# Software-pipelined two-layer graph attention kernel in raw Bass: the TensorE wait on layer-0 outputs ahead of the feature transposes

A Trainium2 kernel in raw Bass, reviewed for correctness before it was run.

## The reference

~~~python
import numpy as np
import jax
import jax.numpy as jnp
def _softmax(x, axis=-1):
    return jax.nn.softmax(x, axis=axis)
def _gelu(x):
    return jax.nn.gelu(x, approximate=True)
def _silu(x):
    return jax.nn.silu(x)
def _sigmoid(x):
    return jax.nn.sigmoid(x)
def _layernorm(x, axis=-1, eps=1e-05):
    m = jnp.mean(x, axis=axis, keepdims=True)
    v = jnp.var(x, axis=axis, keepdims=True)
    return (x - m) / jnp.sqrt(v + eps)
def _scatter_add(tgt, idx, src, axis=0):
    return tgt.at[idx].add(src)
def _segment_sum(src, seg, n):
    return jax.ops.segment_sum(src, seg, n)
kernel_name = 'mk_adj_resnorm_d1_adj_r2_7db58c'
def setup_inputs(seed: int=0):
    np.random.seed(seed)
    _w = jnp.asarray
    def _rec_inputs():
        import jax
        import jax.numpy as jnp
        _gk = jax.random.key(seed)
        x = -0.0004039 + 1 * jax.random.normal(jax.random.fold_in(_gk, 1), (64, 128, 384), jnp.float32)
        _w = (1.0 + jnp.arange(128, dtype=jnp.float32)) ** (-0.5)
        _w = _w / _w.mean()
        _pij = jnp.clip(0.015625 * _w[:, None] * _w[None, :], 0.0, 1.0)
        _a = jax.random.uniform(jax.random.fold_in(_gk, 2), (64, 128, 128)) < _pij
        _af = _a.astype(jnp.float32)
        adj = _af
        return (x, adj)
    x, adj = _rec_inputs()
    def _L0_gnn_setup():
        import jax, jax.numpy as jnp
        import numpy as np
        B, S, H, L = (32, 256, 384, 2)
        def _layer_norm(z, a, b, eps=0.001):
            mu = jnp.mean(z, axis=-1, keepdims=True)
            sigma = jnp.std(z, axis=-1, keepdims=True, ddof=1)
            return (z - mu) / (sigma + eps) * a + b
        key = jax.random.key(seed)
        ks = jax.random.split(key, 6)
        hidden_state = jax.random.normal(ks[0], (B, S, H), dtype=jnp.float32)
        adjacency_matrix = (jax.random.uniform(ks[1], (B, S, S)) < 0.2).astype(jnp.float32)
        W_left = 0.05 * jax.random.normal(ks[2], (L, H, H), dtype=jnp.float32)
        W_right = 0.05 * jax.random.normal(ks[3], (L, H, H), dtype=jnp.float32)
        W_lin = 0.05 * jax.random.normal(ks[4], (L, H, H), dtype=jnp.float32)
        b_lin = jnp.zeros((L, H), dtype=jnp.float32)
        ln_a = jnp.ones((L, H), dtype=jnp.float32)
        ln_b = jnp.zeros((L, H), dtype=jnp.float32)
        return {'hidden_state': hidden_state, 'adjacency_matrix': adjacency_matrix, 'W_left': W_left, 'W_right': W_right, 'W_lin': W_lin, 'b_lin': b_lin, 'ln_a': ln_a, 'ln_b': ln_b}
    _L0_gnn_all = _L0_gnn_setup()
    _L0_gnn_in = {k: v for k, v in _L0_gnn_all.items() if k in ('W_left', 'W_right', 'W_lin', 'b_lin', 'ln_a', 'ln_b')}
    del _L0_gnn_all
    return {'x': x, 'adj': adj, 'L0_gnn_W_left': _L0_gnn_in['W_left'], 'L0_gnn_W_right': _L0_gnn_in['W_right'], 'L0_gnn_W_lin': _L0_gnn_in['W_lin'], 'L0_gnn_b_lin': _L0_gnn_in['b_lin'], 'L0_gnn_ln_a': _L0_gnn_in['ln_a'], 'L0_gnn_ln_b': _L0_gnn_in['ln_b']}
def reference(x, adj, L0_gnn_W_left, L0_gnn_W_right, L0_gnn_W_lin, L0_gnn_b_lin, L0_gnn_ln_a, L0_gnn_ln_b):
    import jax
    import jax.numpy as jnp
    def _L0_gnn_ref(hidden_state, adjacency_matrix, W_left, W_right, W_lin, b_lin, ln_a, ln_b):
        import jax, jax.numpy as jnp
        import numpy as np
        B, S, H, L = (32, 256, 384, 2)
        def _layer_norm(z, a, b, eps=0.001):
            mu = jnp.mean(z, axis=-1, keepdims=True)
            sigma = jnp.std(z, axis=-1, keepdims=True, ddof=1)
            return (z - mu) / (sigma + eps) * a + b
        temper = float(np.sqrt(H))
        adj = adjacency_matrix
        adj_tri = jnp.triu(adj, k=1)
        diag_mask = jnp.triu(adj, k=0) - adj_tri
        h = hidden_state
        for l in range(L):
            m_left = jnp.einsum('bsh,oh->bso', h, W_left[l])
            m_right = jnp.einsum('bsh,oh->bso', h, W_right[l])
            u_left = jnp.einsum('bih,bjh->bij', h, m_left) / temper
            u_right = jnp.einsum('bih,bjh->bij', h, m_right) / temper
            u = u_left * adj_tri + u_left * diag_mask + u_right * jnp.swapaxes(adj_tri, 1, 2)
            delta_exp_u = jnp.exp(u) * adj
            attention = delta_exp_u / (jnp.sum(delta_exp_u, axis=2, keepdims=True) + 1e-10)
            h_lin = jnp.einsum('bsh,oh->bso', h, W_lin[l]) + b_lin[l]
            ctx = jnp.matmul(attention, h_lin)
            h = jax.nn.relu(_layer_norm(ctx, ln_a[l], ln_b[l]))
        return h
    x = _layernorm(x + _L0_gnn_ref(x, adj, L0_gnn_W_left, L0_gnn_W_right, L0_gnn_W_lin, L0_gnn_b_lin, L0_gnn_ln_a, L0_gnn_ln_b), axis=-1)
    return x
_drawn_inputs = setup_inputs
def setup_inputs(seed=0):
    import zlib
    import numpy as np
    out = dict(_drawn_inputs(seed))
    spreads = {'L0_gnn_b_lin': (0.0, 0.1), 'L0_gnn_ln_a': (1.0, 0.2), 'L0_gnn_ln_b': (0.0, 0.1)}
    factors = {}
    for name, (base, spread) in spreads.items():
        noise = np.random.default_rng([zlib.crc32(name.encode()), seed]).standard_normal(out[name].shape)
        drawn = base * np.exp(spread * noise) if base else spread * noise
        out[name] = jnp.asarray(drawn.astype(out[name].dtype))
    for name, factor in factors.items():
        out[name] = (out[name] * factor).astype(out[name].dtype)
    return out
~~~

## The kernel before

This version failed with a data race:

~~~text
RaceCondition: Single-core race (core 0)
WRITE(h1) without proper synchronization with prior op READ(h1) which is PE instruction #4531, but this WRITE is only synchronized with PE instructions through #4512.
Prior Instruction I-2160 :  PE Matmult wait:S[tile_drained]>=353 out=[dt.float32@tile1_set:[[512, 128], [1, 128]]] in=[dt.float32@identity_set:[[128, 128], [1, 128]], dt.float32@h1_set:[[1536, 128], [1, 128]]] start_tensor_calc=True stop_tensor_calc=True is_transpose=True tile_size=(128, 128) tile_position=(0, 0) 
Current Instruction I-4482 :  PL TensorTensor wait:S[gained_done]>=30 out=[dt.float32@h1_set:[[1536, 128], [1, 1536]]] in=[dt.float32@z_set:[[1536, 128], [1, 1536]], dt.float32@offset_set:[[768, 128], [0, 4], [1, 384]]] op=AluOpType.add  update:S[h_done]++1
~~~

~~~python
from contextlib import ExitStack
import concourse.bass as bass
from concourse import mybir
F32 = mybir.dt.float32
F32R = mybir.dt.float32r
ALU = mybir.AluOpType
ACT = mybir.ActivationFunctionType
AX = mybir.AxisListType
B, S, H, L = 64, 128, 384, 2
P = 128
G = 512 // S
NG = B // G
HC = H // P
TOK = G * S
TEMPER = float(H) ** 0.5
LN_EPS = 1e-3
SUM_EPS = 1e-10
OUT_EPS = 1e-5
M_TILES = 2 * HC
UNIT_TILES = M_TILES + G
LEFT, RIGHT, LIN = range(3)
DMA = 16
class Slot:
    def __init__(self, n, tile0, layer=None, prev_layer=None, prev_mask=None, transposes=None,
                 mask_group=None, mask_buf=None, split_group=None, final=None, final_buf=None,
                 prev_second=None, parity=0):
        self.n = n
        self.at = n if isinstance(n, int) else None
        self.tile0 = tile0
        self.layer = layer
        self.prev_layer = prev_layer
        self.prev_mask = prev_mask
        self.prev_second = prev_second
        self.transposes = transposes
        self.mask_group = mask_group
        self.mask_buf = mask_buf
        self.split_group = split_group
        self.final = final
        self.final_buf = final_buf
        self.parity = parity
PAIR_TILES = 2 * UNIT_TILES + HC
def odd_slot(k, k_parity, first=False):
    return Slot(2 * k + 1, PAIR_TILES * k + UNIT_TILES, layer=0,
                prev_layer=0 if first else 1, prev_mask=0 if first else 1 - k_parity,
                prev_second=None if first else k - 1, transposes=k,
                mask_group=k + 1, mask_buf=1 - k_parity, parity=1)
def even_slot(k, k_parity, first=False, last=False):
    return Slot(2 * k + 2, PAIR_TILES * k + 2 * UNIT_TILES + HC, layer=1,
                prev_layer=0, prev_mask=1 - k_parity,
                transposes=k + 1 if last else None,
                split_group=None if last else k + 2,
                final=None if first else k - 1, final_buf=None if first else 1 - k_parity,
                parity=0)
PAIRS = NG - 1
LOOPS = (PAIRS - 3) // 2
assert PAIRS - 1 - 2 * LOOPS == 2
def head_slots():
    return [Slot(0, 0, layer=0, split_group=1, parity=0),
            odd_slot(0, 0, first=True), even_slot(0, 0, first=True)]
def loop_slots(r):
    return [odd_slot(2 * r + 1, 1), even_slot(2 * r + 1, 1),
            odd_slot(2 * r + 2, 0), even_slot(2 * r + 2, 0)]
def tail_slots():
    k = PAIRS - 2
    n = 2 * PAIRS + 1
    return [odd_slot(k, k % 2), even_slot(k, k % 2),
            odd_slot(k + 1, (k + 1) % 2), even_slot(k + 1, (k + 1) % 2, last=True),
            Slot(n, PAIR_TILES * PAIRS + UNIT_TILES + HC, layer=1, prev_layer=1,
                 prev_mask=(NG - 2) % 2, prev_second=NG - 2, parity=n % 2),
            Slot(n + 1, None, prev_layer=1, prev_mask=(NG - 1) % 2, prev_second=NG - 1,
                 final=NG - 2, final_buf=(NG - 2) % 2, parity=(n + 1) % 2),
            Slot(n + 2, None, final=NG - 1, final_buf=(NG - 1) % 2, parity=(n + 2) % 2)]
def drained_before(slot, t):
    return slot.tile0 + (t - 2 if t >= 3 else (0, -2, -1)[t])
def build(nc, x_tok, x_feat, adj_pair, w_feat, b_lin, ln_a, ln_b, identity_in, triangles_in, out):
    ctx = ExitStack()
    with ctx:
        def sb(name, shape, dt=F32):
            return ctx.enter_context(nc.sbuf_tensor(name, shape, dt))
        def psum(name, shape):
            return ctx.enter_context(nc.psum_tensor(name, shape, F32))
        def sem(name):
            return ctx.enter_context(nc.semaphore(name))
        identity = sb("identity", [P, S])
        triangles = sb("triangles", [P, 2, S])
        bias = sb("bias", [P, L, H])
        gain = sb("gain", [P, L, H])
        offset = sb("offset", [P, L, H])
        half = sb("half", [P, G])
        minus_half = sb("minus_half", [P, G])
        unbiased = sb("unbiased", [P, G])
        out_eps = sb("out_eps", [P, G])
        w_hi = sb("w_hi", [P, L, 3, HC, H], F32R)
        w_lo = sb("w_lo", [P, L, 3, HC, H], F32R)
        x_in = sb("x_in", [P, HC, TOK])
        adj = [sb(f"adj{i}", [P, 2, G, S]) for i in range(2)]
        gate = [sb(f"gate{i}", [P, 2, G, S]) for i in range(2)]
        residual = [sb(f"residual{i}", [P, G, H]) for i in range(2)]
        ht_hi = [sb(f"ht_hi{i}", [P, HC, TOK], F32R) for i in range(2)]
        ht_lo = [sb(f"ht_lo{i}", [P, HC, TOK], F32R) for i in range(2)]
        m_hi = sb("m_hi", [P, HC, 2, TOK], F32R)
        m_lo = sb("m_lo", [P, HC, 2, TOK], F32R)
        hlin = sb("hlin", [P, 2, H])
        hlin_hi = sb("hlin_hi", [P, G, H], F32R)
        hlin_lo = sb("hlin_lo", [P, G, H], F32R)
        gated = sb("gated", [P, 2, G, S])
        score = sb("score", [P, G, S])
        expd = sb("expd", [P, G, S])
        delta = sb("delta", [P, G, S])
        att_hi = sb("att_hi", [P, TOK], F32R)
        att_lo = sb("att_lo", [P, TOK], F32R)
        row_sum = sb("row_sum", [P, G])
        row_den = sb("row_den", [P, G])
        row_scale = sb("row_scale", [P, G])
        z = sb("z", [P, G, H])
        stats = sb("stats", [P, G, 6])
        moments = sb("moments", [P, G, 2])
        variance = sb("variance", [P, G])
        sigma = sb("sigma", [P, G])
        ln_den = sb("ln_den", [P, G])
        ln_scale = sb("ln_scale", [P, G])
        ln_shift = sb("ln_shift", [P, G])
        h1 = sb("h1", [P, G, H])
        h2 = sb("h2", [P, G, H])
        out_stats = sb("out_stats", [P, G, 6])
        out_moments = sb("out_moments", [P, G, 2])
        out_var = sb("out_var", [P, G])
        out_scale = sb("out_scale", [P, G])
        result = sb("result", [P, G, H])
        raw_w = [[b[:].rearrange("p b h -> p (b h)")[:, 0:HC * H].rearrange("p (c o) -> p c o", c=HC)
                  for b in bufs] for bufs in ((z, h1, h2), (residual[0], residual[1], result))]
        tile = [psum(f"tile{i}", [P, TOK]) for i in range(3)]
        u_bank = [psum(f"u_bank{i}", [P, 2, 2, S]) for i in range(2)]
        att_bank = psum("att_bank", [P, TOK])
        c_bank = [psum(f"c_bank{i}", [P, H]) for i in range(2)]
        w_in = [[sem(f"w_in{l}{k}") for k in range(3)] for l in range(L)]
        consts_in = sem("consts_in")
        x_landed = sem("x_landed")
        adj_landed = sem("adj_landed")
        residual_landed = sem("residual_landed")
        stored = sem("stored")
        tile_full = sem("tile_full")
        u_full = sem("u_full")
        att_full = sem("att_full")
        c_full = sem("c_full")
        w_hi_done = sem("w_hi_done")
        m_hi_done = sem("m_hi_done")
        hlin_hi_done = sem("hlin_hi_done")
        ht_hi_done = sem("ht_hi_done")
        exp_done = sem("exp_done")
        att_hi_done = sem("att_hi_done")
        z_done = sem("z_done")
        norm_done = sem("norm_done")
        tile_drained = sem("tile_drained")
        w_lo0_done = sem("w_lo0_done")
        x_hi_done = sem("x_hi_done")
        gated_done = sem("gated_done")
        row_sum_done = sem("row_sum_done")
        row_den_done = sem("row_den_done")
        row_scale_done = sem("row_scale_done")
        att_lo_done = sem("att_lo_done")
        stats_done = sem("stats_done")
        moments_done = sem("moments_done")
        ln_den_done = sem("ln_den_done")
        ln_scale_done = sem("ln_scale_done")
        ln_shift_done = sem("ln_shift_done")
        summed_done = sem("summed_done")
        out_stats_done = sem("out_stats_done")
        out_moments_done = sem("out_moments_done")
        result_done = sem("result_done")
        scalars_set = sem("scalars_set")
        w_lo1_done = sem("w_lo1_done")
        x_lo_done = sem("x_lo_done")
        gate_done = sem("gate_done")
        score_done = sem("score_done")
        delta_done = sem("delta_done")
        hlin_lo_done = sem("hlin_lo_done")
        variance_done = sem("variance_done")
        sigma_done = sem("sigma_done")
        gained_done = sem("gained_done")
        h_done = sem("h_done")
        out_var_done = sem("out_var_done")
        out_scale_done = sem("out_scale_done")
        block = ctx.enter_context(nc.Block())
        def chunk(b):
            return slice(b * S, (b + 1) * S)
        @block.sync
        def _(sp):
            sp.dma_start(raw_w[0][LEFT], w_feat[0, LEFT]).then_inc(w_in[0][LEFT], DMA)
            sp.dma_start(x_in[:], x_feat[0]).then_inc(x_landed, DMA)
            sp.dma_start(raw_w[0][RIGHT], w_feat[0, RIGHT]).then_inc(w_in[0][RIGHT], DMA)
            sp.dma_start(raw_w[0][LIN], w_feat[0, LIN]).then_inc(w_in[0][LIN], DMA)
            sp.dma_start(identity[:], identity_in).then_inc(consts_in, DMA)
            sp.dma_start(triangles[:], triangles_in).then_inc(consts_in, DMA)
            sp.dma_start(bias[:], b_lin.partition_broadcast(P)).then_inc(consts_in, DMA)
            sp.dma_start(gain[:], ln_a.partition_broadcast(P)).then_inc(consts_in, DMA)
            sp.dma_start(offset[:], ln_b.partition_broadcast(P)).then_inc(consts_in, DMA)
            sp.dma_start(adj[0][:], adj_pair[0]).then_inc(adj_landed, DMA)
            for kind in range(3):
                sp.dma_start(raw_w[1][kind], w_feat[1, kind]).then_inc(w_in[1][kind], DMA)
            sp.wait_ge(x_lo_done, 1)
            sp.dma_start(x_in[:], x_feat[1]).then_inc(x_landed, DMA)
            sp.wait_ge(adj_landed, DMA)
            sp.dma_start(adj[1][:], adj_pair[1]).then_inc(adj_landed, DMA)
            def load_x(k):
                sp.wait_ge(x_lo_done, k + 2)
                sp.dma_start(x_in[:], x_feat[k + 2]).then_inc(x_landed, DMA)
            def load_adj(k, k_parity):
                sp.wait_ge(delta_done, 2 * k + 1)
                sp.dma_start(adj[1 - k_parity][:], adj_pair[k + 1]).then_inc(adj_landed, DMA)
            def load_residual(k, k_parity):
                sp.dma_start(residual[k_parity][:], x_tok[k]).then_inc(residual_landed, DMA)
            def store(g):
                sp.wait_ge(result_done, g + 1)
                sp.dma_start(out[g], result[:]).then_inc(stored, DMA)
            load_x(0)
            sp.wait_ge(w_lo1_done, 3)
            load_residual(0, 0)
            def pair(k, k_parity):
                load_x(k)
                load_adj(k, k_parity)
                load_residual(k, k_parity)
                store(k - 1)
            with sp.Fori(0, LOOPS) as r:
                pair(2 * r + 1, 1)
                pair(2 * r + 2, 0)
            k = PAIRS - 2
            pair(k, k % 2)
            k = PAIRS - 1
            load_adj(k, k % 2)
            load_residual(k, k % 2)
            store(k - 1)
            load_residual(NG - 1, (NG - 1) % 2)
            store(NG - 2)
            store(NG - 1)
            sp.wait_ge(stored, DMA * NG)
        @block.tensor
        def _(pe):
            def passes(dst, lhs_hi, lhs_lo, rhs_hi, rhs_lo, first, last):
                nc.tensor.matmul(dst, lhs_hi, rhs_hi, start=first, stop=False)
                nc.tensor.matmul(dst, lhs_hi, rhs_lo, start=False, stop=False)
                return nc.tensor.matmul(dst, lhs_lo, rhs_hi, start=False, stop=last)
            def project_tile(s, t):
                side, oc = t // HC, t % HC
                hi, lo = ht_hi[s.parity], ht_lo[s.parity]
                for hc in range(HC):
                    last = passes(tile[t % 3][:],
                                  w_hi[:, s.layer, side, hc, chunk(oc)],
                                  w_lo[:, s.layer, side, hc, chunk(oc)],
                                  hi[:, hc, :], lo[:, hc, :], hc == 0, hc == HC - 1)
                return last
            def slot(s):
                if s.layer is not None:
                    if s.at == 0:
                        pe.wait_ge(x_lo_done, 1)
                        for t in range(M_TILES):
                            if t % HC == 0:
                                pe.wait_ge(w_lo0_done, t // HC + 1)
                            if t >= 3:
                                pe.wait_ge(tile_drained, drained_before(s, t))
                            project_tile(s, t).then_inc(tile_full, 1)
                        pe.wait_ge(w_lo0_done, 3)
                    else:
                        if s.layer == 0:
                            pe.wait_ge(x_lo_done, s.mask_group + 1)
                        elif s.at == 2:
                            pe.wait_ge(w_lo1_done, 3)
                        for t in range(HC):
                            pe.wait_ge(tile_drained, drained_before(s, t))
                            project_tile(s, t).then_inc(tile_full, 1)
                if s.prev_layer is not None:
                    pe.wait_ge(delta_done, s.n)
                    if s.at == 1:
                        pe.wait_ge(consts_in, 5 * DMA)
                    else:
                        pe.wait_ge(att_lo_done, s.n - 1)
                    for b in range(G):
                        last = nc.tensor.transpose(att_bank[:, chunk(b)], delta[:, b, :], identity[:])
                    last.then_inc(att_full, 1)
                if s.layer is not None and s.at != 0:
                    for t in range(HC, M_TILES):
                        pe.wait_ge(tile_drained, drained_before(s, t))
                        project_tile(s, t).then_inc(tile_full, 1)
                if s.prev_layer is not None:
                    pe.wait_ge(att_lo_done, s.n)
                    pe.wait_ge(hlin_lo_done, G * s.n)
                    for b in range(G):
                        if s.at != 1 or b >= 2:
                            pe.wait_ge(z_done, G * (s.n - 1) + b - 1)
                        passes(c_bank[b % 2][:], att_hi[:, chunk(b)], att_lo[:, chunk(b)],
                               hlin_hi[:, b, :], hlin_lo[:, b, :], True, True).then_inc(c_full, 1)
                if s.layer is None:
                    return
                hi, lo = ht_hi[s.parity], ht_lo[s.parity]
                for b in range(G):
                    t = M_TILES + b
                    pe.wait_ge(tile_drained, drained_before(s, t))
                    for hc in range(HC):
                        last = passes(tile[t % 3][:, 0:H], hi[:, hc, chunk(b)], lo[:, hc, chunk(b)],
                                      w_hi[:, s.layer, LIN, hc, :], w_lo[:, s.layer, LIN, hc, :],
                                      hc == 0, hc == HC - 1)
                    last.then_inc(tile_full, 1)
                if s.transposes is not None:
                    pe.wait_ge(h_done, 1 if s.at == 1 else s.n - 1)
                    for hc in range(HC):
                        t = UNIT_TILES + hc
                        pe.wait_ge(tile_drained, drained_before(s, t))
                        for b in range(G):
                            last = nc.tensor.transpose(tile[t % 3][:, chunk(b)], h1[:, b, chunk(hc)],
                                                       identity[:])
                        last.then_inc(tile_full, 1)
                pe.wait_ge(tile_drained, s.tile0 + M_TILES)
                for b in range(G):
                    if b % 2 == 0 and s.at != 0:
                        pe.wait_ge(gated_done, 2 * (s.n - 1) + b // 2 + 1)
                    for hc in range(HC):
                        last = passes(u_bank[b // 2][:, b % 2, :, :], hi[:, hc, chunk(b)], lo[:, hc, chunk(b)],
                                      m_hi[:, hc, :, chunk(b)], m_lo[:, hc, :, chunk(b)],
                                      hc == 0, hc == HC - 1)
                    if b % 2 == 1:
                        last.then_inc(u_full, 1)
            for s in head_slots():
                slot(s)
            with pe.Fori(0, LOOPS) as r:
                for s in loop_slots(r):
                    slot(s)
            for s in tail_slots():
                slot(s)
        @block.scalar
        def _(act):
            def split_weights(layer):
                for kind in range(3):
                    act.wait_ge(w_in[layer][kind], DMA)
                    nc.scalar.activation(w_hi[:, layer, kind], raw_w[layer][kind], ACT.Copy)\
                      .then_inc(w_hi_done, 1)
            def slot(s):
                if s.prev_layer is not None:
                    act.wait_ge(score_done, s.n)
                    nc.scalar.activation(expd[:], score[:], ACT.Exp, scale=1.0 / TEMPER)\
                      .then_inc(exp_done, 1)
                if s.layer is not None:
                    for t in range(HC):
                        act.wait_ge(tile_full, s.tile0 + t + 1)
                        nc.scalar.activation(m_hi[:, t % HC, t // HC, :], tile[t % 3][:], ACT.Copy)\
                          .then_inc(m_hi_done, 1)
                if s.prev_layer is not None:
                    act.wait_ge(att_full, s.n)
                    nc.scalar.activation(att_hi[:], att_bank[:], ACT.Copy).then_inc(att_hi_done, 1)
                if s.layer is not None:
                    for t in range(HC, M_TILES):
                        act.wait_ge(tile_full, s.tile0 + t + 1)
                        nc.scalar.activation(m_hi[:, t % HC, t // HC, :], tile[t % 3][:], ACT.Copy)\
                          .then_inc(m_hi_done, 1)
                if s.prev_layer is not None:
                    act.wait_ge(row_scale_done, s.n)
                    if s.at != 1:
                        act.wait_ge(h_done, s.n - 1)
                    for b in range(G):
                        act.wait_ge(c_full, G * (s.n - 1) + b + 1)
                        nc.scalar.activation(z[:, b, :], c_bank[b % 2][:], ACT.Copy,
                                             scale=row_scale[:, b:b + 1]).then_inc(z_done, 1)
                def hlin_high(b):
                    act.wait_ge(tile_drained, s.tile0 + M_TILES + b + 1)
                    nc.scalar.activation(hlin_hi[:, b, :], hlin[:, b % 2, :], ACT.Copy)\
                      .then_inc(hlin_hi_done, 1)
                if s.layer is not None:
                    hlin_high(0)
                    hlin_high(1)
                if s.prev_layer is not None:
                    act.wait_ge(ln_shift_done, s.n)
                    for b in range(G):
                        last = nc.scalar.activation(z[:, b, :], z[:, b, :], ACT.Identity,
                                                    bias=ln_shift[:, b:b + 1], scale=ln_scale[:, b:b + 1])
                    last.then_inc(norm_done, 1)
                if s.layer is not None:
                    hlin_high(2)
                    hlin_high(3)
                if s.transposes is not None:
                    for hc in range(HC):
                        act.wait_ge(tile_full, s.tile0 + UNIT_TILES + hc + 1)
                        nc.scalar.activation(ht_hi[1 - s.parity][:, hc, :], tile[(UNIT_TILES + hc) % 3][:],
                                             ACT.Relu).then_inc(ht_hi_done, 1)
            split_weights(0)
            head = head_slots()
            slot(head[0])
            split_weights(1)
            for s in head[1:]:
                slot(s)
            with act.Fori(0, LOOPS) as r:
                for s in loop_slots(r):
                    slot(s)
            for s in tail_slots():
                slot(s)
        @block.vector
        def _(dve):
            def split_x(s, group, buf):
                dve.wait_ge(x_landed, DMA * (group + 1))
                nc.vector.tensor_copy(ht_hi[buf][:], x_in[:]).then_inc(x_hi_done, 1)
            def m_low(s, t):
                dve.wait_ge(m_hi_done, M_TILES * s.n + t + 1)
                nc.vector.tensor_tensor(m_lo[:, t % HC, t // HC, :], tile[t % 3][:],
                                        m_hi[:, t % HC, t // HC, :].bitcast(F32), ALU.subtract)\
                  .then_inc(tile_drained, 1)
            def slot(s):
                prev, unit, final = s.prev_layer is not None, s.layer is not None, s.final is not None
                if prev:
                    for k in range(2):
                        dve.wait_ge(u_full, 2 * (s.n - 1) + k + 1)
                        nc.vector.tensor_tensor(
                            gated[:, :, 2 * k:2 * k + 2, :],
                            u_bank[k][:].rearrange("p b s j -> p s b j"),
                            gate[s.prev_mask][:, :, 2 * k:2 * k + 2, :], ALU.mult).then_inc(gated_done, 1)
                if unit:
                    m_low(s, 0)
                if s.split_group is not None:
                    split_x(s, s.split_group, 1 - s.parity)
                if unit:
                    m_low(s, 1)
                if prev:
                    dve.wait_ge(delta_done, s.n)
                    nc.vector.reduce_sum(row_sum[:], delta[:], AX.X).then_inc(row_sum_done, 1)
                    dve.wait_ge(row_sum_done, s.n)
                    nc.vector.tensor_scalar(row_den[:], row_sum[:], SUM_EPS, None, ALU.add)\
                      .then_inc(row_den_done, 1)
                    dve.wait_ge(row_den_done, s.n)
                    nc.vector.reciprocal(row_scale[:], row_den[:]).then_inc(row_scale_done, 1)
                if final:
                    dve.wait_ge(residual_landed, DMA * (s.final + 1))
                    dve.wait_ge(h_done, s.n - 1)
                    res = residual[s.final_buf]
                    nc.vector.scalar_tensor_tensor(out=res[:], in0=h2[:], scalar=0.0, in1=res[:],
                                                   op0=ALU.max, op1=ALU.add).then_inc(summed_done, 1)
                if unit:
                    m_low(s, 2)
                if prev:
                    dve.wait_ge(att_hi_done, s.n)
                    nc.vector.tensor_tensor(att_lo[:], att_bank[:], att_hi[:].bitcast(F32), ALU.subtract)\
                      .then_inc(att_lo_done, 1)
                if final:
                    dve.wait_ge(summed_done, s.final + 1)
                    for b in range(G):
                        last = nc.vector.bn_stats(out_stats[:, b, :], res[:, b, :])
                    last.then_inc(out_stats_done, 1)
                    dve.wait_ge(out_stats_done, s.final + 1)
                if unit:
                    m_low(s, 3)
                if final:
                    for b in range(G):
                        last = nc.vector.bn_aggr(out_moments[:, b, :], out_stats[:, b, :])
                    last.then_inc(out_moments_done, 1)
                if unit:
                    m_low(s, 4)
                    m_low(s, 5)
                if final:
                    dve.wait_ge(out_scale_done, s.final + 1)
                    dve.wait_ge(stored, DMA * s.final)
                    for b in range(G):
                        last = nc.vector.tensor_scalar(result[:, b, :], res[:, b, :],
                                                       out_moments[:, b, 0:1], out_scale[:, b:b + 1],
                                                       ALU.subtract, ALU.mult)
                    last.then_inc(result_done, 1)
                if prev:
                    for b in range(G):
                        dve.wait_ge(z_done, G * (s.n - 1) + b + 1)
                        nc.vector.bn_stats(stats[:, b, :], z[:, b, :]).then_inc(stats_done, 1)
                    dve.wait_ge(stats_done, G * s.n)
                def hlin_bias(b):
                    dve.wait_ge(tile_full, s.tile0 + M_TILES + b + 1)
                    if s.at != 0 or b >= 2:
                        dve.wait_ge(hlin_lo_done, G * s.n + b - 1)
                    nc.vector.tensor_tensor(hlin[:, b % 2, :], tile[(M_TILES + b) % 3][:, 0:H],
                                            bias[:, s.layer, :], ALU.add).then_inc(tile_drained, 1)
                if unit:
                    if s.at == 0:
                        dve.wait_ge(consts_in, 5 * DMA)
                    hlin_bias(0)
                if prev:
                    for b in range(G):
                        last = nc.vector.bn_aggr(moments[:, b, :], stats[:, b, :])
                    last.then_inc(moments_done, 1)
                    dve.wait_ge(sigma_done, s.n)
                    nc.vector.tensor_scalar(ln_den[:], sigma[:], LN_EPS, None, ALU.add)\
                      .then_inc(ln_den_done, 1)
                    dve.wait_ge(ln_den_done, s.n)
                    nc.vector.reciprocal(ln_scale[:], ln_den[:]).then_inc(ln_scale_done, 1)
                    dve.wait_ge(ln_scale_done, s.n)
                    nc.vector.scalar_tensor_tensor(out=ln_shift[:], in0=moments[:, :, 0], scalar=-1.0,
                                                   in1=ln_scale[:], op0=ALU.mult, op1=ALU.mult)\
                      .then_inc(ln_shift_done, 1)
                if unit:
                    hlin_bias(1)
                    hlin_bias(2)
                    hlin_bias(3)
                if s.transposes is not None:
                    for hc in range(HC):
                        dve.wait_ge(ht_hi_done, HC * s.transposes + hc + 1)
                        nc.vector.scalar_tensor_tensor(
                            out=ht_lo[1 - s.parity][:, hc, :], in0=tile[(UNIT_TILES + hc) % 3][:], scalar=0.0,
                            in1=ht_hi[1 - s.parity][:, hc, :].bitcast(F32), op0=ALU.max, op1=ALU.subtract)\
                          .then_inc(tile_drained, 1)
            split_x(None, 0, 0)
            for kind in range(3):
                dve.wait_ge(w_hi_done, kind + 1)
                nc.vector.tensor_tensor(w_lo[:, 0, kind], raw_w[0][kind], w_hi[:, 0, kind].bitcast(F32),
                                        ALU.subtract).then_inc(w_lo0_done, 1)
            for s in head_slots():
                slot(s)
            with dve.Fori(0, LOOPS) as r:
                for s in loop_slots(r):
                    slot(s)
            for s in tail_slots():
                slot(s)
        @block.gpsimd
        def _(pool):
            def split_x(group, buf):
                pool.wait_ge(x_hi_done, group + 1)
                nc.gpsimd.tensor_tensor(ht_lo[buf][:], x_in[:], ht_hi[buf][:].bitcast(F32),
                                        ALU.subtract).then_inc(x_lo_done, 1)
            def mask(group, buf):
                pool.wait_ge(adj_landed, DMA * (group + 1))
                nc.gpsimd.tensor_tensor(gate[buf][:], adj[buf][:],
                                        triangles[:].unsqueeze(2).to_broadcast([P, 2, G, S]),
                                        ALU.mult).then_inc(gate_done, 1)
            def slot(s):
                prev, unit, final = s.prev_layer is not None, s.layer is not None, s.final is not None
                if prev:
                    pool.wait_ge(gated_done, 2 * s.n)
                    nc.gpsimd.tensor_tensor(score[:], gated[:, 0], gated[:, 1], ALU.add)\
                      .then_inc(score_done, 1)
                    pool.wait_ge(exp_done, s.n)
                    nc.gpsimd.tensor_tensor(delta[:], expd[:], adj[s.prev_mask][:, 0], ALU.mult)\
                      .then_inc(delta_done, 1)
                if s.split_group is not None:
                    split_x(s.split_group, 1 - s.parity)
                if s.mask_group is not None:
                    mask(s.mask_group, s.mask_buf)
                if final:
                    pool.wait_ge(out_moments_done, s.final + 1)
                    nc.gpsimd.tensor_tensor(out_var[:], out_moments[:, :, 1], out_eps[:], ALU.add)\
                      .then_inc(out_var_done, 1)
                    pool.wait_ge(out_var_done, s.final + 1)
                    nc.gpsimd.tensor_tensor(out_scale[:], out_var[:], minus_half[:], ALU.pow)\
                      .then_inc(out_scale_done, 1)
                if prev:
                    pool.wait_ge(moments_done, s.n)
                    nc.gpsimd.tensor_tensor(variance[:], moments[:, :, 1], unbiased[:], ALU.mult)\
                      .then_inc(variance_done, 1)
                    pool.wait_ge(variance_done, s.n)
                    nc.gpsimd.tensor_tensor(sigma[:], variance[:], half[:], ALU.pow)\
                      .then_inc(sigma_done, 1)
                def hlin_low(b):
                    pool.wait_ge(hlin_hi_done, G * s.n + b + 1)
                    nc.gpsimd.tensor_tensor(hlin_lo[:, b, :], hlin[:, b % 2, :],
                                            hlin_hi[:, b, :].bitcast(F32), ALU.subtract)\
                      .then_inc(hlin_lo_done, 1)
                if unit:
                    hlin_low(0)
                    hlin_low(1)
                if prev:
                    pool.wait_ge(norm_done, s.n)
                    wide = [P, G, H]
                    a = gain[:, s.prev_layer:s.prev_layer + 1, :].to_broadcast(wide)
                    nc.gpsimd.tensor_tensor(z[:], z[:], a, ALU.mult).then_inc(gained_done, 1)
                    pool.wait_ge(gained_done, s.n)
                    b_ = offset[:, s.prev_layer:s.prev_layer + 1, :].to_broadcast(wide)
                    if s.prev_layer == 1:
                        pool.wait_ge(summed_done, s.prev_second)
                    dst = h2 if s.prev_layer else h1
                    nc.gpsimd.tensor_tensor(dst[:], z[:], b_, ALU.add).then_inc(h_done, 1)
                if unit:
                    hlin_low(2)
                    hlin_low(3)
            for constant, value in ((half, 0.5), (minus_half, -0.5), (unbiased, H / (H - 1.0)),
                                    (out_eps, OUT_EPS)):
                nc.gpsimd.memset(constant[:], value).then_inc(scalars_set, 1)
            split_x(0, 0)
            pool.wait_ge(consts_in, 5 * DMA)
            mask(0, 0)
            pool.wait_ge(scalars_set, 4)
            head = head_slots()
            slot(head[0])
            for kind in range(3):
                pool.wait_ge(w_hi_done, 3 + kind + 1)
                nc.gpsimd.tensor_tensor(w_lo[:, 1, kind], raw_w[1][kind], w_hi[:, 1, kind].bitcast(F32),
                                        ALU.subtract).then_inc(w_lo1_done, 1)
            for s in head[1:]:
                slot(s)
            with pool.Fori(0, LOOPS) as r:
                for s in loop_slots(r):
                    slot(s)
            for s in tail_slots():
                slot(s)
def kernel(x, adj, L0_gnn_W_left, L0_gnn_W_right, L0_gnn_W_lin, L0_gnn_b_lin, L0_gnn_ln_a, L0_gnn_ln_b):
    import numpy as np
    import concourse.bacc as bacc
    from concourse.bass_utils import run_bass_kernel_spmd
    x, adj = np.asarray(x), np.asarray(adj)
    x_tok = x.reshape(NG, G, S, H).transpose(0, 2, 1, 3)
    x_feat = x.reshape(NG, G, S, HC, P).transpose(0, 4, 3, 1, 2).reshape(NG, P, HC, TOK)
    adj_tok = adj.reshape(NG, G, S, S).transpose(0, 2, 1, 3)
    adj_t = adj.reshape(NG, G, S, S).transpose(0, 3, 1, 2)
    w = np.stack([np.asarray(a) for a in (L0_gnn_W_left, L0_gnn_W_right, L0_gnn_W_lin)], axis=1)
    w_feat = w.reshape(L, 3, H, HC, P).transpose(0, 1, 4, 3, 2)
    arrays = {
        "x_tok": x_tok, "x_feat": x_feat, "adj_pair": np.stack([adj_tok, adj_t], axis=2),
        "w_feat": w_feat, "b_lin": L0_gnn_b_lin, "ln_a": L0_gnn_ln_a, "ln_b": L0_gnn_ln_b,
        "identity_in": np.eye(S, dtype=np.float32),
        "triangles_in": np.stack([np.triu(np.ones((S, S), np.float32)),
                                  np.tril(np.ones((S, S), np.float32), -1)], axis=1),
    }
    nc = bacc.Bacc("TRN2", target_bir_lowering=False, num_devices=1)
    in_map, args = {}, []
    for name, a in arrays.items():
        a = np.ascontiguousarray(a)
        in_map[name + "_dram"] = a
        args.append(nc.dram_tensor(name + "_dram", a.shape, F32, kind="ExternalInput").ap())
    out = nc.dram_tensor("out_dram", (NG, S, G, H), F32, kind="ExternalOutput").ap()
    build(nc, *args, out)
    r = run_bass_kernel_spmd(nc, [in_map], core_ids=[0])
    got = r.results[0]["out_dram"]
    return np.ascontiguousarray(got.transpose(0, 2, 1, 3).reshape(B, S, H))
~~~

## The change

The kernel pipelines 16 groups of four graphs through two GNN layers over 34 slots, with hand-written semaphores between five engines. In most slots that transpose `h1`, the data was written one slot earlier. In slot 1 and in the last even slot (`2 * PAIRS`) it is written in the same slot. The edit makes TensorE wait for `h_done` of the current slot in both of these cases.

~~~diff
--- before.py
+++ after.py
@@ -300,9 +300,9 @@
                                       w_hi[:, s.layer, LIN, hc, :], w_lo[:, s.layer, LIN, hc, :],
                                       hc == 0, hc == HC - 1)
                     last.then_inc(tile_full, 1)
                 if s.transposes is not None:
-                    pe.wait_ge(h_done, 1 if s.at == 1 else s.n - 1)
+                    pe.wait_ge(h_done, s.n if s.at in (1, 2 * PAIRS) else s.n - 1)
                     for hc in range(HC):
                         t = UNIT_TILES + hc
                         pe.wait_ge(tile_drained, drained_before(s, t))
                         for b in range(G):
~~~

## The check

The check is the build for the chip, then a run in the instruction-level simulator with its race detector on. The run must end, and the outputs must be finite and agree with the reference within bounds. The ways it can end:

A. it passes
B. a data race: two accesses to the same memory (SBUF, PSUM or DRAM) that nothing orders, a PSUM bank conflict among them
C. a semaphore race: a wait that different increments can meet, or an increment or clear that is not ordered with a wait and can change what the wait sees
D. deadlock or hang: instructions wait on each other for ever, whether the build finds the cycle, the simulator stops, or the run times out
E. NaN or inf turns up in an output or on the way
F. wrong values: finite, but they differ from the reference by more than the check allows
G. a read of memory that was never written or still holds another tile's data, or an access out of bounds
H. the build refuses the kernel: no space, an operand or instruction that the hardware rules do not allow, or a check of the builder such as low-precision accumulation
I. the chip stops the program with an error

## The review, before the run

**Slot arithmetic.** `NG` = 16, `PAIRS` = 15 and `LOOPS` = 6. The head is slots 0–2, the loop covers 3–26 and the tail 27–33. GpSimd adds one to `h_done` in every slot with a `prev_layer`, so slot n brings it to n.

**The changed wait.**
- An odd slot 2k+1 transposes group k, whose `h1` was written in slot 2k. `s.n - 1` is right there.
- Slot 1 writes and transposes group 0 in the same slot, so 1 is right.
- Slot 30 is `even_slot(14, 0, last=True)`. It has `prev_layer=0` for group 15 and `transposes=15`, so it needs `h_done` ≥ 30.
- `2 * PAIRS` is 30, and tail slots have a plain integer `n`, so `s.at` is 30 and the branch is taken.
- Loop slots have `s.at` None and keep `s.n - 1`.
- The reported race fits. Slot 30 has `tile0` = 23·14+23 = 345, and `drained_before` at t=10 gives 353, the value in the message.

**Deadlock from the longer wait.** `h_done` = 30 needs `norm_done`, and GpSimd's `hlin_low(0)` and `hlin_low(1)` come before it.
- Those two need `hlin_bias(0)` and `hlin_bias(1)`, fed by LIN tiles that TensorE issues before the wait.
- `ln_shift_done` needs `z_done` and `sigma_done`, which come from `c_full`, also issued earlier in slot 30.
- `hlin_bias(3)` waits for `hlin_lo_done` ≥ 122, reached by `hlin_low(1)`. `hlin_low(2)` and `hlin_low(3)` sit after `h_done` and are not needed.
- Besides waits for counts of slot 29, the only addition over slot 1 is `final=13`. It needs `h_done` ≥ 29, `residual_landed` ≥ 224 and `stored` ≥ 208, none of them behind the TensorE wait.
- No cycle.

**`h1` overwrite.** Slots 31 and 32 write `h2`, so nothing overwrites `h1` after slot 30. The slot-30 write follows `c_full` of slot 30, which TensorE issues after slot 29's transposes.

**`ht_hi[1]` and `ht_lo[1]` in slot 30.** These were last written by VectorE and GpSimd for group 15 and read by TensorE in slot 29. The new writes follow `tile_full` of slot 30, which follows those reads. Slot 1 does the same with buffer 0. `ht_hi_done` waits for 45+hc+1, after 15 earlier transposing slots of three each. Slot 31's t=0 waits for `tile_drained` ≥ 358 = 345+13, covering all of `ht_lo`.

**Slots 31–33, which the earlier failure may have hidden.**
- Slot lengths 10 and 13 are both 1 mod 3, so the tile-bank rotation and `drained_before` still match.
- Slot 32 needs `u_full` = 64 and `hlin_lo_done` = 128. The 32 unit slots supply exactly these.
- The `h2` write in slot 31 waits for `summed_done` ≥ 14, and in slot 32 for ≥ 15. VectorE supplies the latter before it needs anything from that write.
- `load_residual(15)` follows `store(13)`, whose `result_done` ≥ 14 frees `residual[1]`.
- `stored` ends at 256, as SP waits. `tile0=None` is never used in slots without a layer.

**DMA semaphores.** Residuals 14 and 15 may both be outstanding on `residual_landed`, a loose spot. The loop has the same overlap, and the earlier run got through it to slot 30. Adjacency and x loads are separated by their consumers, the first two adjacency loads by SP's own wait.

**Values.**
- `gate` holds `triu(adj)` and the strict lower part of the transposed `adj`, as the reference does.
- Weight, feature and token layouts agree, and the output is transposed back correctly.
- The `H/(H-1)` factor gives `ddof=1`. Epsilon is added to sigma inside the layer and to the variance at the end.
- ReLU is applied in both halves of the transposed split and in the final sum.
- An empty adjacency row gives 0·1e10 = 0 and sigma 0, which stays finite.
- The three-pass hi/lo products should hold near-fp32 accuracy.

**Least trusted.** The tail after slot 30, and the numeric bounds: the earlier version stopped before any value was compared.

A 88%, B 4%, C 2%, D 2%, E 0.5%, F 2.5%, G 0.5%, H 0.3%, I 0.2%.

Forecast: A

## The result

The version failed with a semaphore race.

~~~text
SemaphoreRace: DVE (I-4080) waits for semaphore $109 residual_landed >= 240, which can be met by SP (I-149) (incremented it to 240) and also by SP (I-152) (incremented it to 256): on hardware the wait may pass after either.
~~~

## The repair

A later version passed the same check. Against the failing version:

~~~diff
--- before.py
+++ after.py
@@ -137,7 +137,7 @@
         consts_in = sem("consts_in")
         x_landed = sem("x_landed")
         adj_landed = sem("adj_landed")
-        residual_landed = sem("residual_landed")
+        residual_landed = [sem(f"residual_landed{i}") for i in range(2)]
         stored = sem("stored")
         tile_full = sem("tile_full")
         u_full = sem("u_full")
@@ -209,7 +209,7 @@
                 sp.wait_ge(delta_done, 2 * k + 1)
                 sp.dma_start(adj[1 - k_parity][:], adj_pair[k + 1]).then_inc(adj_landed, DMA)
             def load_residual(k, k_parity):
-                sp.dma_start(residual[k_parity][:], x_tok[k]).then_inc(residual_landed, DMA)
+                sp.dma_start(residual[k_parity][:], x_tok[k]).then_inc(residual_landed[k_parity], DMA)
             def store(g):
                 sp.wait_ge(result_done, g + 1)
                 sp.dma_start(out[g], result[:]).then_inc(stored, DMA)
@@ -425,7 +425,7 @@
                     dve.wait_ge(row_den_done, s.n)
                     nc.vector.reciprocal(row_scale[:], row_den[:]).then_inc(row_scale_done, 1)
                 if final:
-                    dve.wait_ge(residual_landed, DMA * (s.final + 1))
+                    dve.wait_ge(residual_landed[s.final_buf], DMA // 2 * (s.final - s.final_buf) + DMA)
                     dve.wait_ge(h_done, s.n - 1)
                     res = residual[s.final_buf]
                     nc.vector.scalar_tensor_tensor(out=res[:], in0=h2[:], scalar=0.0, in1=res[:],
~~~

## Why

**The fault.** All 16 residual loads count on one semaphore:

`sp.dma_start(residual[k_parity][:], x_tok[k]).then_inc(residual_landed, DMA)`

VectorE waits on it with `dve.wait_ge(residual_landed, DMA * (s.final + 1))`. In slot 32, `final` is `NG - 2` = 14, so the wait is for 16·15 = 240. Load 14 is the fifteenth and brings the count to 240. Load 15 is the sixteenth and brings it to 256. These are the two increments in the message.

**Why both can meet the wait.** SP's tail runs `load_residual(k, k % 2)` with k = 14, then `store(k - 1)`, then `load_residual(NG - 1, (NG - 1) % 2)`. The only wait between the two loads is `sp.wait_ge(result_done, g + 1)` with g = 13, that is 14. VectorE raises that count in slot 30, which has `final` = 13. It shows that residual 13 was consumed and that buffer `residual[1]` is free. It says nothing of load 14 having landed or of the slot-32 wait having passed. Load 15 can therefore be in flight, or finished, before VectorE reaches the wait for 240.

**Why it appears only now.** The `residual_landed` lines are the same in the version before. That run stopped at the slot-30 write of `h1`, ahead of slot 32. The edit of the `h_done` wait removed that stop and did not cause this fault.

**Why the loop was not reported.** In the loop, load k+1 may likewise be issued before the wait for load k, which is in slot 2k+4. There, however, SP issues `load_adj` for pair k+1 after residual load k. GpSimd waits for that adjacency in slot 2k+3 (`mask`, group k+2). VectorE waits for `delta_done` of slot 2k+4 ahead of its residual wait. VectorE has thus already met a later SP transfer. After load 14 no x or adjacency load is left, and the `stored` wait in slot 32 comes after the residual wait. If the checker takes SP's issue order as ordering the transfers, this separates 240 from the earlier waits. That is an inference; no run shows the checker's rule.

**The repair.** Three places form one change.
- `residual_landed` becomes a list of two semaphores.
- `load_residual` increments `residual_landed[k_parity]`.
- The wait becomes `residual_landed[s.final_buf]` with `DMA // 2 * (s.final - s.final_buf) + DMA`.

For `final` = 14 the target is 8·14 + 16 = 128. Even loads 0 to 14 are eight loads, 8·16 = 128. For `final` = 15 it is 8·14 + 16 = 128, again eight loads.

Load k+2 is the next on the same semaphore. SP issues it after `store(k)`, which needs `result_done` ≥ k+1. VectorE raises that after its wait for load k. No later increment on that semaphore can therefore be pending when the wait is met.

This is a cure, and it also covers the overlap inside the loop. No line of the repair is unrelated. The repaired version passed the whole check, so the `h_done` edit, the remaining tail and the values hold there.

## On a chip

It can do harm on a chip: the page "DMA: Bandwidth & Descriptors" of the Trainium skill says that when two DMAs in flight share a semaphore, early engine completions of the second can fill the count before the first has fully landed, and VectorE would then read parts of `residual[0]` stale. By the code, load 15 waits for slot 30's result while the last wait ahead of load 14 is for slot 29's `delta_done`, so the window is probably rarely hit; no chip run is shown.

## The review in hindsight

The review reached the right place and dismissed it: "Residuals 14 and 15 may both be outstanding on `residual_landed`, a loose spot. The loop has the same overlap, and the earlier run got through it to slot 30." It gave C 2 %.

A loop that went unreported was taken as a sign that the tail was safe, without checking that VectorE knows as much in both. In the loop a later adjacency load reaches VectorE through `mask` and `delta_done` before the residual wait. After load 14 SP issues no such load.

The direct test needed no comparison: wait for 240, next increment to 256, and only `result_done` ≥ 14 between the two loads, which slot 30 already meets. Nothing there orders load 15 after the slot-32 wait.

The review of the `h_done` edit itself was right, as was naming the tail after slot 30 as least trusted.

## What to carry to other kernels

For each wait on a DMA semaphore, find the next increment of that semaphore and the line that keeps it from being issued until the wait has passed or, as SP's own wait for `adj_landed` does here, until the counted loads have landed. With double buffers loaded ahead, use one semaphore per buffer, so that the wait that holds a reload until its buffer is free also orders the next increment. Check the pipeline tail separately, because transfers that follow a load inside the loop may be missing there, and a fix that removes an early stop exposes code that no run has reached.
